# Transformer layer: causal attention and a top-2 routed expert feed-forward

A Trainium2 kernel in raw Bass, and a series of changes to it. Each change is traced through the code, then its result is given.

The kernel runs one transformer layer in phases: setup, projection, routing, attention, experts and output. Each phase gives each engine that it uses its own instruction stream inside a block, and counting semaphores order the streams. In attention, PE walks the `STEPS` of each of 16 groups, scalar writes exponentials into three `prob` sets, gpsimd masks the diagonal blocks, and PE sums the values into `ps_o`. Ring units, placed between the steps by `RING_PLACE`, find the row maxima of later groups and turn the finished heads. The output phase handles 32 tiles through four slots, adding the two weighted expert rows to the attention result before each tile is stored to `out`.

## The inputs

The reference program's inputs, by name, type and shape:

~~~text
L0_attn_idx: float32 [4, 1024, 256]
L0_attn_Wq: float32 [256, 256]
L0_attn_bq: float32 [256]
L0_attn_Wk: float32 [256, 256]
L0_attn_bk: float32 [256]
L0_attn_Wv: float32 [256, 256]
L0_attn_bv: float32 [256]
L0_attn_Wo: float32 [256, 256]
L0_attn_bo: float32 [256]
L0_ffn_Wr: float32 [256, 8]
L0_ffn_Wg: float32 [8, 256, 256]
L0_ffn_Wu: float32 [8, 256, 256]
L0_ffn_Wd: float32 [8, 256, 256]
~~~

## The kernel

This version passes the check below. Parts that the changes do not touch are left out, as marked.

~~~python
from contextlib import ExitStack
import numpy as np
import concourse.bass as bass
from concourse import mybir
F32 = mybir.dt.float32
F32R = mybir.dt.float32r
BF16 = mybir.dt.bfloat16
U32 = mybir.dt.uint32
ACT = mybir.ActivationFunctionType
ALU = mybir.AluOpType
AX = mybir.AxisListType
P = 128
B, T, C = 4, 1024, 256
H, D = 16, 16
E, I = 8, 256
EPS = 1e-5
LIMIT = 7.0
MASKED = -1e30
KC = C // P
TILES = B * T // P
SUP = 4
SW = SUP * P
NSUP = TILES // SUP
HG = 4
NG = H // HG
GROUPS = B * NG
GC = HG * D
QT = T // P
SCALE = 1.0 / D ** 0.5
VW = 32
Q_PARTS = [0, 0, 0, 1, 1, 2]
K_PARTS = [0, 1, 2, 0, 1, 0]
PR = D * len(Q_PARTS)
SR = PR + 3
STACKS = NG
MOE_UNROLL = 8
MOE_TILES = -(-((2 * B * T + E * (P - 1)) // P) // MOE_UNROLL) * MOE_UNROLL
ZERO_TILES = MOE_TILES // NSUP
ROW = C + 1
def wait(engine, semaphore, value):
    if isinstance(value, int) and value <= 0:
        return
    engine.wait_ge(semaphore, value)
def wait_alone(engine, semaphore, value, passed):
    if isinstance(value, int) and value <= 0:
        return
    engine.wait_ge(semaphore, value)
    engine.sem_inc(passed, 1)
def semaphores(nc, stack, names):
    return [stack.enter_context(nc.semaphore(n)) for n in names.split()]
def setup_phase(nc, m, a):
    with ExitStack() as stack:
        w_raw = stack.enter_context(nc.sbuf_tensor("w_raw", [P, KC, 4 * C + E], F32))
        loaded, built, hi_ready, lo_ready = semaphores(
            nc, stack, "weights_loaded constants_built weights_hi weights_lo")
        block = stack.enter_context(nc.Block())
        rows = lambda w: w.rearrange("(k p) c -> p k c", p=P)
        x_all = m["attn"][:].rearrange("p g t c -> p (g t c)").rearrange("p (n j c) -> p n j c", n=NSUP, j=SUP)
        x_view = a["x"].rearrange("b (n j p) c -> p (b n) j c", p=P, j=SUP)
        @block.sync
        def _(sp):
            for w, at in ((a["Wq"], 0), (a["Wk"], C), (a["Wv"], 2 * C), (a["Wr"], 3 * C), (a["Wo"], 3 * C + E)):
                sp.dma_start(w_raw[:, :, at:at + w.shape[1]], rows(w)).then_inc(loaded, 16)
            for n in range(2):
                sp.dma_start(x_all[:, n], x_view[:, n]).then_inc(m["x_loaded"][n], 16)
            for n, v in enumerate((a["bq"], a["bk"])):
                sp.dma_start(m["qk_bias"][:, n, :], v.rearrange("(k p) -> p k", p=P),
                             allow_slow_non_contiguous=True).then_inc(loaded, 16)
            for n, v in enumerate((a["bv"], a["bo"])):
                sp.dma_start(m["row_bias"][:, n, :], v.rearrange("(o c) -> o c", o=1).broadcast_to([P, C])).then_inc(loaded, 16)
        @block.scalar
        def _(act):
            act.wait_ge(loaded, 16 * 9)
            nc.scalar.activation(m["w_hi"][:], w_raw[:], ACT.Copy).then_inc(hi_ready, 1)
            act.wait_ge(lo_ready, 1)
        @block.vector
        def _(dve):
            nc.vector.memset(m["eps"][:], EPS)
            dve.wait_ge(hi_ready, 1)
            nc.vector.tensor_tensor(m["w_lo"][:], w_raw[:], m["w_hi"][:].bitcast(F32), ALU.subtract).then_inc(lo_ready, 1)
        @block.gpsimd
        def _(pool):
            zeros = nc.gpsimd.memset(m["ident"][:], 0.0)
            nc.gpsimd.memset(m["ident_b"][:], 0.0)
            nc.gpsimd.memset(m["mask_b"][:], 0.0).then_inc(built, 1)
            pool.wait_ge(built, 1)
            for t in (m["ident"], m["ident_b"]):
                nc.gpsimd.affine_select(out=t[:], in_=t[:], compare_op=ALU.not_equal, fill=1.0, base=0,
                                        pattern=[[-1, P]], channel_multiplier=1)
            nc.gpsimd.affine_select(out=m["mask_b"][:], in_=m["mask_b"][:], compare_op=ALU.is_ge, fill=MASKED,
                                    base=0, pattern=[[-1, P]], channel_multiplier=1)
            for par in range(2):
                nc.gpsimd.memset(m["v_ext"][:, par], 0.0).then_inc(built, 1)
            pool.wait_ge(built, 3)
            for par in range(2):
                nc.gpsimd.memset(m["v_ext"][:, par, :, :, D:D + 1], 1.0).then_inc(built, 1)
def project_phase(nc, m, x, xn_dram, parts_dram, slots_dram):
    with ExitStack() as stack:
        sb = lambda name, shape, dt=F32: stack.enter_context(nc.sbuf_tensor(name, shape, dt))
        ps = lambda name, shape: stack.enter_context(nc.psum_tensor(name, shape, F32))
# ... lines 101 to 111 left out
        zeros, spare = sb("zeros", [P, ZERO_TILES, ROW]), sb("spare", [P, MOE_TILES], U32)
        zeros_ready, zeroed, spare_ready = semaphores(nc, stack, "zeros_ready zeroed spare_ready")
        x_loaded = m["x_loaded"]
        xn_stored = semaphores(nc, stack, "xn_stored_even xn_stored_odd")
        stored = semaphores(nc, stack, "parts_stored_even parts_stored_odd")
        block = stack.enter_context(nc.Block())
        x_view = x.rearrange("b (n j p) c -> p (b n) j c", p=P, j=SUP)
# ... lines 119 to 121 left out
        PARTS_STORED = 16 * 3 * len(units)
        def rounds(engine, body):
            body(0, False)
            with engine.Fori(1, NSUP // 2 - 1) as it:
                body(it, False)
            body(NSUP // 2 - 1, True)
        @block.sync
        def _(sp):
            for n in range(2, NSUP):
                wait(sp, x_loaded[n % 2], 16 * (n // 2))
                sp.dma_start(x_all[:, n], x_view[:, n]).then_inc(x_loaded[n % 2], 16)
            def body(it, last):
                for par in range(2):
                    n = 2 * it + par
                    wait(sp, part2_ready, 4 * (n + 1))
                    for r in range(3):
                        for q, k in units:
                            sp.dma_start(parts_view[r, q, k, par][:, bass.ds(it, 1)],
                                         part[:, par, r, q, k].rearrange("p (o t) -> p o t", o=1)).then_inc(stored[par], 16)
            rounds(sp, body)
            for par in range(2):
                sp.wait_ge(xn_stored[par], 16 * NSUP // 2)
                sp.wait_ge(stored[par], PARTS_STORED * NSUP // 2)
        def root(n, par):
            nc.scalar.wait_ge(mv_ready, n + 1)
            nc.scalar.activation(std[:, par], mv[:, par, :, 1], ACT.Sqrt, bias=m["eps"][:, 0:1]).then_inc(std_ready, 1)
        @block.scalar
        def _(act):
            def hi(n, par):
                act.wait_ge(xt_in_psum, n + 1)
                wait(act, v_in_psum, SUP * (n - 1))
                nc.scalar.activation(xt_hi[:, par], ps_xt[:], ACT.Copy).then_inc(hi_ready, 1)
                act.dma_start(xn_view[:, bass.ds(n, 1)], xn[:, par:par + 1]).then_inc(xn_stored[par], 16)
            def body(it, last):
                for par in range(2):
                    n = 2 * it + par
                    if not last:
                        root(n + 2, par)
                    if not (last and par):
                        hi(n + 1, 1 - par)
                    for u, (q, k) in enumerate(units):
                        act.wait_ge(qk_in_psum, 4 * n + u + 1)
                        wait(act, stored[par], PARTS_STORED * it)
                        nc.scalar.activation(part[:, par, 0, q, k], ps_qk[:, q, k], ACT.Identity,
                                             bias=m["qk_bias"][:, q, k:k + 1]).then_inc(part0_ready, 1)
                        if u:
                            second_part(n, par, u - 1)
                    second_part(n, par, len(units) - 1)
# ... lines 170 to 178 left out
        def _(dve):
# ... lines 180 to 203 left out
            def body(it, last):
                for par in range(2):
# ... lines 206 to 208 left out
                    if not (last and par):
                        lo(n + 1, 1 - par)
                    if not last:
                        normalise(n + 2, par, it + 1)
                    for u, (q, k) in enumerate(units):
                        dve.wait_ge(part0_ready, 4 * n + u + 1)
                        wait(dve, part2_ready, 4 * (n - 1))
# ... lines 216 to 218 left out
                    for j in range(SUP):
                        dve.wait_ge(v_in_psum, SUP * n + j + 1)
                        nc.vector.tensor_tensor(
                            m["v_all"][:, bass.ds(NG * it, NG), SUP * par + j, :],
                            ps_v[:, j % 2, :C].rearrange("p (g c) -> p g c", g=NG),
                            m["row_bias"][:, 0].rearrange("p (g c) -> p g c", g=NG), ALU.add)
                        nc.vector.tensor_copy(m["logits"][:, SUP * n + j],
                                              ps_v[:, j % 2, C:C + E]).then_inc(v_ready, 1)
            for n in range(2):
                moments(n, n, 0)
            for n in range(2):
                normalise(n, n, 0)
            lo(0, 0)
            rounds(dve, body)
        @block.gpsimd
        def _(pool):
            nc.gpsimd.memset(m["k_stack"][PR:P], 1.0).then_inc(zeros_ready, 1)
            pool.wait_ge(zeros_ready, 1)
            nc.gpsimd.memset(zeros[:], 0.0).then_inc(zeros_ready, 1)
            nc.gpsimd.iota(m["token_row"][:], [[2 * P, TILES], [1, 2]], base=0, channel_multiplier=2)
            pool.wait_ge(zeros_ready, 2)
            nc.gpsimd.iota(spare[:], [[P, MOE_TILES]], base=2 * B * T, channel_multiplier=1).then_inc(zeros_ready, 1)
            pool.wait_ge(zeros_ready, 3)
            def body(it, last):
                for par in range(2):
                    n = 2 * it + par
                    wait_alone(pool, zeroed, 16 * n, m["passed"])
                    nc.gpsimd.tensor_copy(zeros[:, :, C:].bitcast(U32),
                                          spare[:, bass.ds(ZERO_TILES * n, ZERO_TILES)].rearrange("p (j o) -> p j o", o=1)).then_inc(spare_ready, 1)
                    wait_alone(pool, xn_ready, n + 1, m["passed"])
                    wait_alone(pool, spare_ready, n + 1, m["passed"])
                    pool.dma_start(slots_dram.rearrange("(i j p) c -> p i j c", p=P, j=ZERO_TILES)[:, bass.ds(n, 1)],
                                   zeros[:].rearrange("p (o j) c -> p o j c", o=1)).then_inc(zeroed, 16)
                    wait(pool, stored[par], PARTS_STORED * it)
                    for u, (q, k) in enumerate(units):
                        wait_alone(pool, part1_ready, 4 * n + u + 1, m["passed"])
                        nc.gpsimd.tensor_tensor(part[:, par, 2, q, k], rest[:, par, q, k], part[:, par, 1, q, k],
                                                ALU.subtract).then_inc(part2_ready, 1)
            rounds(pool, body)
            pool.wait_ge(zeroed, 16 * NSUP)
# ... lines 259 to 270 left out
            def body(it, last):
                for par in range(2):
                    n = 2 * it + par
                    if not (last and par):
                        transposes(n + 1, 1 - par)
                    pe.wait_ge(lo_ready, n + 1)
                    for u, (q, k) in enumerate(units):
                        wait(pe, rest_ready, 4 * n + u - 3)
                        terms = [(w, v, c) for c in range(KC) for w, v in passes(par)]
                        for i, (w, v, c) in enumerate(terms):
                            last_mm = nc.tensor.matmul(ps_qk[:, q, k], w[:, c, q * C + k * P:q * C + (k + 1) * P],
                                                       v[:, par, c], start=(i == 0), stop=(i == len(terms) - 1))
                        last_mm.then_inc(qk_in_psum, 1)
                    for j in range(SUP):
                        wait(pe, v_ready, SUP * n + j - 1)
                        for i, (w, v, c) in enumerate(terms):
                            last_mm = nc.tensor.matmul(ps_v[:, j % 2, :C + E], v[:, par, c, j * P:(j + 1) * P],
                                                       w[:, c, 2 * C:3 * C + E], start=(i == 0), stop=(i == len(terms) - 1))
                        last_mm.then_inc(v_in_psum, 1)
            transposes(0, 0)
            rounds(pe, body)
def route_phase(nc, m):
    with ExitStack() as stack:
        sb = lambda name, shape, dt=F32: stack.enter_context(nc.sbuf_tensor(name, shape, dt))
        ps = lambda name, shape: stack.enter_context(nc.psum_tensor(name, shape, F32))
# ... lines 296 to 309 left out
        def _(pool):
            nc.gpsimd.iota(order[:], [[0, TILES], [-1, E]], base=E, channel_multiplier=0,
                           allow_small_or_imprecise_dtypes=True).then_inc(built, 1)
            nc.gpsimd.iota(number[:], [[1, MOE_TILES], [0, E]], base=0, channel_multiplier=0,
                           allow_small_or_imprecise_dtypes=True).then_inc(built, 1)
            nc.gpsimd.memset(ones[:], 1.0).then_inc(built, 1)
            pool.wait_ge(built, 3)
            nc.gpsimd.affine_select(out=upper[:], in_=ones[:], compare_op=ALU.is_gt, fill=0.0, base=0,
                                    pattern=[[1, P]], channel_multiplier=-1).then_inc(built, 1)
        @block.scalar
        def _(act):
            act.wait_ge(gap_ready, 1)
            nc.scalar.activation(gap[:], gap[:], ACT.Exp).then_inc(exp_ready, 1)
        @block.tensor
        def _(pe):
            pe.wait_ge(built, 4)
            pe.wait_ge(chosen_ready, 1)
            nc.tensor.matmul(ps_rank[:], upper[:], chosen[:], start=True, stop=True)
            nc.tensor.matmul(ps_count[:], ones[:], chosen[:], start=True, stop=True).then_inc(counted, 1)
        @block.vector
        def _(dve):
            chain = [0]
            def link(ins):
                chain[0] += 1
                ins.then_inc(step, 1)
                dve.wait_ge(step, chain[0])
# ... lines 336 to 351 left out
            link(ts(total[:], gap[:], 1.0, None, ALU.add))
            link(nc.vector.reciprocal(m["weight"][:, 0], total[:]))
            link(tt(m["weight"][:, 1], gap[:], m["weight"][:, 0], ALU.mult))
            dve.wait_ge(counted, 1)
            link(nc.vector.tensor_copy(scan[:, 0], ps_count[:]))
            at, shift = 0, 1
            while shift < TILES:
                nc.vector.tensor_copy(scan[:, 1 - at, :shift], scan[:, at, :shift])
                link(tt(scan[:, 1 - at, shift:], scan[:, at, shift:], scan[:, at, :TILES - shift], ALU.add))
                at, shift = 1 - at, 2 * shift
            incl = scan[:, at]
            link(ts(need[:], incl[:, TILES - 1], 1.0 / P, (P - 1.0) / P - 0.498, ALU.mult, ALU.add))
            link(nc.vector.tensor_copy(need_int[:], need[:]))
            link(nc.vector.tensor_copy(need[:], need_int[:]))
            link(nc.vector.memset(start[:, 0], 0.0))
            link(nc.vector.tensor_copy(start[:, 0, 1:], need[:, :E - 1]))
            for n, shift in enumerate((1, 2, 4)):
                nc.vector.tensor_copy(start[:, n + 1, :shift], start[:, n, :shift])
                link(tt(start[:, n + 1, shift:], start[:, n, shift:], start[:, n, :E - shift], ALU.add))
            link(tt(t0[:], incl, ps_count[:], ALU.subtract))
            link(tt(t0[:], t0[:], ps_rank[:], ALU.add))
            link(ts(need[:], start[:, 3], float(P), None, ALU.mult))
            link(tt(t0[:], t0[:], per_expert(need[:], TILES), ALU.add))
            for n, mark in enumerate((first, second)):
                link(tt(left[:], t0[:], mark[:], ALU.mult))
                link(nc.vector.tensor_reduce(total[:], left[:], AX.X, ALU.add))
                link(nc.vector.tensor_copy(m["slot"][:, n], total[:]))
            link(tt(number[:], per_expert(start[:, 3], MOE_TILES), number[:], ALU.is_le))
            link(nc.vector.tensor_reduce(owner[:], number[:, :, 1:], AX.X, ALU.add))
            link(nc.vector.tensor_copy(m["owner"][:], owner[:]))
STEPS = [(half, i) for half in range(2) for i in [0, *range(max(4 * half, 1), 4 * half + 4), *range(1, 4 * half)]]
DIAGONAL = [s for s, (half, i) in enumerate(STEPS) if i >= 4 * half]
LAG = 2
P_SETS = 3
S_BANKS = 3
MAX_UNITS = [(j, h, n) for j in range(QT) for n in (4 if j < 2 else 2 if j < 4 else 1,) for h in range(0, HG, n)]
AHEAD = 3
ROWS_BEHIND = 16
RING = ([("max", 1, u) for u in range(AHEAD, ROWS_BEHIND)] + [("rows", 0, 0)]
        + [("max", 1, u) for u in range(ROWS_BEHIND, len(MAX_UNITS))] + [("turn", 1, 0)]
        + [("max", 2, u) for u in range(AHEAD)] + [("rows", 0, 1)])
def ring_places():
    def columns(r):
        if r[0] == "rows":
            return SW
        j, _, heads = MAX_UNITS[r[2]]
        return (j + 1) * P * heads + P
    step_width = [SW * (half + 1) - max(SW * half, P * i) + P for half, i in STEPS]
    head_places = [(s, h) for s in range(len(STEPS)) for h in range(HG)]
    units = RING[:RING.index(("turn", 1, 0))]
    total, all_time = sum(map(columns, units)), HG * sum(step_width)
    places, at, time = {}, 0, 0
    for n, r in enumerate(units):
        while at < len(head_places) - 1 and time * total < sum(map(columns, units[:n])) * all_time:
            time += step_width[head_places[at][0]]
            at += 1
        places[r] = head_places[at]
    return places
RING_PLACE = {r: "end" for r in RING}
RING_PLACE.update(ring_places())
RING_PLACE["turn", 1, 0] = (len(STEPS), "sums")
FIRST_RING = [("max", 0, u) for u in range(len(MAX_UNITS))] + [("turn", 0, 0)] + [("max", 1, u) for u in range(AHEAD)]
def attention_phase(nc, m, parts_dram, xn_dram, slots_dram):
    with ExitStack() as stack:
        sb = lambda name, shape, dt=F32: stack.enter_context(nc.sbuf_tensor(name, shape, dt))
        ps = lambda name, shape: stack.enter_context(nc.psum_tensor(name, shape, F32))
        prob, heads_out = sb("prob", [P, P_SETS, HG, SW]), sb("heads_out", [P, 2, SW])
        neg_max, max_part = sb("neg_max", [P, 2, HG, QT]), sb("max_part", [HG * QT, 2, 3, P], BF16)
        max_rest, recip = sb("max_rest", [HG * QT, 2, P]), sb("recip", [P, 2, 4, HG])
        ps_ring, ps_s, ps_o = ps("ps_ring", [P, 2, 1024]), ps("ps_s", [P, S_BANKS, SW]), ps("ps_o", [P, SW])
        (scores_done, exp_done, masked, values_done, ring_done, ring_free, split, split_ready, copied, recip_ready,
         v_ready) = semaphores(nc, stack, "scores_done exp_done masked values_done ring_done ring_free "
                               "split split_ready heads_copied recip_ready v_ext_ready")
        loaded = semaphores(nc, stack, "stack_loaded_even stack_loaded_odd")
        max_loaded = semaphores(nc, stack, "max_loaded_even max_loaded_odd")
        rows, row_slot = sb("rows", [P, 2, 2, 2, ROW]), sb("row_slot", [P, 2, 2, 2], U32)
        rows_loaded = semaphores(nc, stack, "rows_loaded_even rows_loaded_odd")
        scattered = semaphores(nc, stack, "scattered_even scattered_odd")
# ... lines 430 to 434 left out
        LOADS = 16 * 2 * len(Q_PARTS)
        NS = len(STEPS)
        def rounds(engine, body):
            with engine.Fori(0, B - 1) as it:
                for g in range(NG):
                    body(NG * it + g, it, g, False)
            for g in range(NG):
                body(NG * (B - 1) + g, B - 1, g, True)
        def group_pairs(it, g):
            return NG // 2 * it + g // 2
# ... lines 445 to 452 left out
        def score_bank(s, h):
            return (HG * s + h) % S_BANKS
# ... lines 455 to 459 left out
        def _(sp):
            def load(n, g, buf):
                for which, (stk, parts) in enumerate(((q_stack, Q_PARTS), (k_stack, K_PARTS))):
                    for r, part in enumerate(parts):
                        sp.dma_start(stk[D * r:D * (r + 1), buf], view[which, part, n]).then_inc(loaded[g % 2], 16)
            def max_rows(k2, g):
                sp.wait_ge(split_ready, k2)
# ... lines 467 to 469 left out
            def load_rows(n, it, g):
                wait_alone(sp, rows_free, n + 1, m["passed"])
                for which in range(2):
                    sp.dma_start(rows[:, g % 2:g % 2 + 1, :, which, :C], rows_view[:, bass.ds(n, 1)]).then_inc(rows_loaded[g % 2], 16)
            for n in range(2):
                load(n, n, n)
            load_rows(0, 0, 0)
            max_rows(1, 0)
            def body(n, it, g, last):
                if not (last and g + 2 >= NG):
                    sp.wait_ge(scores_done, len(STEPS) * HG * n + 1)
                    load(n + 2, g, (g + 2) % STACKS)
                if not (last and g + 1 >= NG):
                    load_rows(n + 1, it, g + 1)
                    max_rows(n + 2, g + 1)
            rounds(sp, body)
        @block.gpsimd
        def _(pool):
            def values(n, g):
                nc.gpsimd.tensor_copy(v_ext[:, g % 2, :, :, :D],
                                      m["v_all"][:, n].rearrange("p k (h d) -> p k h d", h=HG)).then_inc(v_ready, 1)
            values(0, 0)
            pool.sem_inc(rows_free, 2)
            def scatter(n, it, g):
                nc.gpsimd.tensor_copy(row_slot[:, g % 2], m["slot"][:, :, bass.ds(2 * n, 2)]).then_inc(slot_copied, 1)
                nc.gpsimd.tensor_copy(rows[:, g % 2, :, :, C:].bitcast(U32).rearrange("p j w o -> p j (w o)"),
                                      m["token_row"][:, bass.ds(2 * n, 2), :]).then_inc(slot_copied, 1)
                pool.wait_ge(slot_copied, 2 * n + 2)
                wait_alone(pool, rows_loaded[g % 2], 32 * (group_pairs(it, g) + 1), m["passed"])
                for j in range(2):
                    for which in range(2):
                        nc.gpsimd.indirect_dma_start(
                            slots_dram, bass.IndirectOffsetOnAxis(ap=row_slot[:, g % 2, which, j:j + 1], axis=0),
                            rows[:, g % 2, j, which], None).then_inc(scattered[g % 2], 16)
            def body(n, it, g, last):
                for d, s in enumerate(DIAGONAL):
                    wait_alone(pool, exp_done, S_BANKS + HG * (NS * n + s + 1), m["passed"])
                    block_ = prob[:, s % P_SETS, :, :P]
                    nc.gpsimd.affine_select(out=block_, in_=block_, compare_op=ALU.is_ge, fill=0.0, base=0,
                                            pattern=[[0, HG], [1, P]], channel_multiplier=-1).then_inc(masked, 1)
                    if d == 1 and not (last and g + 1 >= NG):
                        pool.wait_ge(values_done, P_SETS + NS * n)
                        values(n + 1, g + 1)
                    if d == 2:
                        scatter(n, it, g)
                wait_alone(pool, scattered[g % 2], 64 * (group_pairs(it, g) + 1), m["passed"])
                pool.sem_inc(rows_free, 1)
            rounds(pool, body)
        @block.scalar
        def _(act):
            act.sem_inc(exp_done, S_BANKS)
            act.sem_inc(copied, 1)
            def copy_out(n, g, half, at):
                act.wait_ge(values_done, P_SETS + NS * n + (4, NS)[half])
                act.wait_ge(ring_done, at - len(RING))
                nc.scalar.activation(heads_out[:, half], ps_o[:], ACT.Copy).then_inc(copied, 1)
            def body(n, it, g, last):
                for s in range(NS):
                    for h in range(HG):
                        _, w = width(s)
                        U = HG * (NS * n + s) + h
                        act.wait_ge(scores_done, U + 1)
                        if h == 0:
                            act.wait_ge(values_done, NS * n + s + 1)
                        nc.scalar.activation(prob[:, s % P_SETS, h, :w], ps_s[:, score_bank(s, h), :w], ACT.Exp,
                                             scale=SCALE).then_inc(exp_done, 1)
                        if (s, h) == (6, 0):
                            copy_out(n, g, 0, len(FIRST_RING) + len(RING) * n)
                copy_out(n, g, 1, len(FIRST_RING) + len(RING) * n)
            rounds(act, body)
        @block.vector
        def _(dve):
            def ring(unit, n, it, g, at, slot):
                kind, ahead, u = unit
                dve.wait_ge(ring_done, at + 1)
                gg = g + ahead
                if kind == "max":
# ... lines 547 to 578 left out
            def body(n, it, g, last):
                for r, at, slot in ring_units(it, g, last):
                    ring(r, n, it, g, at, slot)
            rounds(dve, body)
        @block.tensor
        def _(pe):
            def ring(unit, n, it, g, at, slot):
                kind, ahead, u = unit
                gg = g + ahead
                if kind == "turn":
                    wait(pe, ring_free, at)
                    nc.tensor.transpose(ps_ring[:HG * QT, slot, :P], neg_max[:, gg % 2].rearrange("p h j -> p (h j)"),
                                        m["ident"][:]).then_inc(ring_done, 1)
                    return
                wait(pe, ring_free, at - 1)
                if kind == "rows":
                    pe.wait_ge(copied, 2 * n + u + 2)
# ... lines 596 to 601 left out
                if u == 0:
                    pe.wait_ge(loaded[gg % 2], LOADS * (group_pairs(it, gg) + 1))
                buf = gg % STACKS
                stride = P if heads == 4 and j == 0 else 256 if heads == 4 else 512
# ... lines 606 to 621 left out
            def scores(n, it, g, s, h):
                half, i = STEPS[s]
                first, w = width(s)
                U = HG * (NS * n + s) + h
# ... lines 626 to 630 left out
            def sums(n, g, s):
                half, i = STEPS[s]
                first, w = width(s)
                pe.wait_ge(exp_done, S_BANKS + HG * (NS * n + s + 1))
                if s in DIAGONAL:
                    pe.wait_ge(masked, len(DIAGONAL) * n + DIAGONAL.index(s) + 1)
                if i == 0:
                    pe.wait_ge(copied, 2 * n + half + 1)
                if s == 0:
                    pe.wait_ge(v_ready, n + 1)
# ... lines 641 to 645 left out
            def body(n, it, g, last):
                places = {}
                for r, at, slot in ring_units(it, g, last):
                    places.setdefault(RING_PLACE[r], []).append((r, at, slot))
                def ring_behind(place):
                    for r, at, slot in places.get(place, []):
                        ring(r, n, it, g, at, slot)
                for s in range(NS + LAG):
                    if s < NS:
                        for h in range(HG):
                            scores(n, it, g, s, h)
                            ring_behind((s, h))
                    if s >= LAG:
                        sums(n, g, s - LAG)
                        ring_behind((s, "sums"))
                ring_behind("end")
            rounds(pe, body)
def expert_phase(nc, m, a, slots_dram, y_dram):
    with ExitStack() as stack:
        sb = lambda name, shape, dt=F32: stack.enter_context(nc.sbuf_tensor(name, shape, dt))
        ps = lambda name, shape: stack.enter_context(nc.psum_tensor(name, shape, F32))
        W = 2 * I + C
# ... lines 668 to 681 left out
        ROUNDS = MOE_TILES // MOE_UNROLL
        TURN, GU, HT, DOWN = 1, 2, 3, 4
        def rounds(engine, body):
            body(0, lambda k: 0 <= k)
            with engine.Fori(1, ROUNDS) as it:
                body(it, lambda k: True)
            body(ROUNDS, lambda k: k < MOE_TILES)
        def tiles(it, valid):
            for r in range(MOE_UNROLL):
                k = MOE_UNROLL * it + r
                ok = (lambda back, k=k: valid(k - back) if isinstance(k, int) else True)
                yield k, r, ok
        @block.sync
        def _(sp):
            for e in range(E):
                wait(sp, w_lo_ready, e - 1)
                for w, at in ((a["Wg"], 0), (a["Wu"], I), (a["Wd"], 2 * I)):
                    sp.dma_start(w_raw[:, e % 2, :, at:at + I], w[e].rearrange("(c p) i -> p c i", p=P)).then_inc(w_loaded[e % 2], 16)
            def body(it, valid):
                for k, r, ok in tiles(it, valid):
                    if ok(0):
                        wait(sp, y_sent[r], 16 * it)
                        sp.dma_start(x_in[:, r:r + 1], x_view[:, bass.ds(k, 1)]).then_inc(x_loaded[r], 16)
            rounds(sp, body)
        @block.scalar
        def _(act):
            for e in range(E):
                act.wait_ge(w_loaded[e % 2], 48 * (e // 2 + 1))
                nc.scalar.activation(w_hi[:, e], w_raw[:, e % 2], ACT.Copy).then_inc(w_hi_ready, 1)
            def body(it, valid):
                for k, r, ok in tiles(it, valid):
# ... lines 713 to 736 left out
        def _(pool):
            def body(it, valid):
                for k, r, ok in tiles(it, valid):
                    if ok(GU):
                        j, q = k - GU, (r - GU) % 2
                        wait_alone(pool, gate_ready, j + 1, m["passed"])
                        wait_alone(pool, inner_ready, j - 1, m["passed"])
                        nc.gpsimd.tensor_scalar(clipped[:, q], gate[:, q], LIMIT, -LIMIT, ALU.min, ALU.max).then_inc(clip_ready, 1)
                    if ok(DOWN + 1):
                        j, rj = k - DOWN - 1, (r - DOWN - 1) % MOE_UNROLL
                        wait_alone(pool, y_copied, j + 1, m["passed"])
                        nc.gpsimd.indirect_dma_start(
                            y_dram, bass.IndirectOffsetOnAxis(ap=x_in[:, rj, C:].bitcast(U32), axis=0),
                            y_out[:, rj], None).then_inc(y_sent[rj], 16)
            rounds(pool, body)
            for r in range(MOE_UNROLL):
                pool.wait_ge(y_sent[r], 16 * ROUNDS)
        @block.vector
        def _(dve):
            for e in range(E):
                dve.wait_ge(w_hi_ready, e + 1)
                nc.vector.tensor_tensor(w_lo[:, e], w_raw[:, e % 2], w_hi[:, e].bitcast(F32), ALU.subtract).then_inc(w_lo_ready, 1)
            def body(it, valid):
                for k, r, ok in tiles(it, valid):
                    if ok(TURN):
                        j, q = k - TURN, (r - TURN) % 2
                        dve.wait_ge(x_hi, j + 1)
                        nc.vector.tensor_tensor(xt_lo[:, q], ps_xt[:, q, :C].rearrange("p (c t) -> p c t", c=KC),
                                                xt_hi[:, q].bitcast(F32), ALU.subtract).then_inc(x_lo, 1)
                    if ok(HT):
                        j, q = k - HT, (r - HT) % 2
                        dve.wait_ge(h_hi, j + 1)
                        nc.vector.tensor_tensor(ht_lo[:, q], ps_ht[:, q, :C].rearrange("p (c t) -> p c t", c=KC),
                                                ht_hi[:, q].bitcast(F32), ALU.subtract).then_inc(h_lo, 1)
                    if ok(GU):
                        j, q = k - GU, (r - GU) % 2
                        dve.wait_ge(clip_ready, j + 1)
                        wait(dve, h_turned, j - 1)
                        nc.vector.tensor_tensor(inner[:, q], ps_gu[:, q, I:], clipped[:, q], ALU.mult).then_inc(inner_ready, 1)
            rounds(dve, body)
# ... lines 777 to 820 left out
def output_phase(nc, m, x, y_dram, out):
    with ExitStack() as stack:
        sb = lambda name, shape, dt=F32: stack.enter_context(nc.sbuf_tensor(name, shape, dt))
        ps = lambda name, shape: stack.enter_context(nc.psum_tensor(name, shape, F32))
        RU = 4
        x_in, biased, heads, both, first, two, result = (sb(n, [P, RU, C]) for n in (
            "res_in", "biased", "heads", "both", "first_y", "two", "result"))
        y_in = sb("y_in", [P, RU, 2, C])
        a_hi, a_lo = (sb(n, [P, 2, KC, P], F32R) for n in ("a_hi", "a_lo"))
        ps_at, ps_z = (ps(n, [P, 2, 512]) for n in ("ps_at", "ps_z"))
        (heads_ready, turned, hi_ready, lo_ready, projected, biased_ready, both_ready, first_ready, two_ready,
         result_ready) = semaphores(nc, stack, "heads_ready heads_turned a_hi_ready a_lo_ready projected biased_ready "
                                    "both_ready first_ready two_ready result_ready")
        loaded = semaphores(nc, stack, " ".join(f"tile_loaded_{r}" for r in range(RU)))
        stored = semaphores(nc, stack, " ".join(f"out_stored_{r}" for r in range(RU)))
        block = stack.enter_context(nc.Block())
        x_view = x.rearrange("b (j p) c -> p (b j) c", p=P)
        y_view = y_dram[:2 * B * T].rearrange("(t p w) c -> p t w c", p=P, w=2)
        out_view = out.rearrange("b (j p) c -> p (b j) c", p=P)
        WO = 3 * C + E
        LOADED = 32
        def rounds(engine, body):
            body(0)
            with engine.Fori(1, TILES // RU) as it:
                body(it)
        def tiles(it):
            for r in range(RU):
                yield RU * it + r, r
        @block.sync
        def _(sp):
            def body(it):
                for t, r in tiles(it):
                    wait(sp, result_ready, t - RU + 1)
                    sp.dma_start(x_in[:, r:r + 1], x_view[:, bass.ds(t, 1)]).then_inc(loaded[r], 16)
                    sp.dma_start(y_in[:, r:r + 1], y_view[:, bass.ds(t, 1)]).then_inc(loaded[r], 16)
                    if not isinstance(t, int) or t >= RU - 1:
                        store(t - RU + 1, (r + 1) % RU)
            def store(t, r):
                sp.wait_ge(result_ready, t + 1)
                sp.dma_start(out_view[:, bass.ds(t, 1)], result[:, r:r + 1]).then_inc(stored[r], 16)
            rounds(sp, body)
            for t in range(TILES - RU + 1, TILES):
                store(t, t % RU)
            for r in range(RU):
                sp.wait_ge(stored[r], 16 * TILES // RU)
        @block.gpsimd
        def _(pool):
            def finish(t, r, it):
                wait_alone(pool, two_ready, t + 1, m["passed"])
                pool.wait_ge(first_ready, t + 1)
                wait(pool, stored[r], 16 * it)
                nc.gpsimd.tensor_tensor(result[:, r], two[:, r], first[:, r], ALU.add).then_inc(result_ready, 1)
            def body(it):
                for t, r in tiles(it):
                    wait_alone(pool, loaded[r], LOADED * (it + 1), m["passed"])
                    wait(pool, both_ready, t - RU + 1)
                    nc.gpsimd.tensor_tensor(biased[:, r], x_in[:, r], m["row_bias"][:, 1], ALU.add).then_inc(biased_ready, 1)
                    if r or not isinstance(it, int):
                        finish(t - 1, (r - 1) % RU, it if r else it - 1)
            rounds(pool, body)
            finish(TILES - 1, RU - 1, TILES // RU - 1)
        @block.scalar
        def _(act):
            def body(it):
                for t, r in tiles(it):
                    wait(act, turned, t - RU + 1)
                    nc.scalar.activation(heads[:, r].rearrange("p (g c) -> p g c", g=NG), m["attn"][:, :, t],
                                         ACT.Copy).then_inc(heads_ready, 1)
                    act.wait_ge(loaded[r], LOADED * (it + 1))
                    wait(act, result_ready, t - RU + 1)
                    nc.scalar.activation(first[:, r], y_in[:, r, 0], ACT.Copy,
                                         scale=m["weight"][:, 0, bass.ds(t, 1)]).then_inc(first_ready, 1)
                    act.wait_ge(turned, t + 1)
                    wait(act, projected, t - 1)
                    nc.scalar.activation(a_hi[:, r % 2], ps_at[:, r % 2, :C].rearrange("p (c t) -> p c t", c=KC),
                                         ACT.Copy).then_inc(hi_ready, 1)
            rounds(act, body)
        @block.vector
        def _(dve):
            def low(t, r):
# ... lines 901 to 903 left out
            def add(t, r, it):
# ... lines 905 to 907 left out
                dve.wait_ge(both_ready, t + 1)
                dve.wait_ge(loaded[r], LOADED * (it + 1))
                wait(dve, result_ready, t - RU + 1)
                nc.vector.scalar_tensor_tensor(out=two[:, r], in0=y_in[:, r, 1], scalar=m["weight"][:, 1, bass.ds(t, 1)],
                                               in1=both[:, r], op0=ALU.mult, op1=ALU.add).then_inc(two_ready, 1)
            def body(it):
                for t, r in tiles(it):
                    low(t, r)
                    if r or not isinstance(it, int):
                        add(t - 1, (r - 1) % RU, it if r else it - 1)
# ... lines 918 to 920 left out
        def _(pe):
            terms = [(w, v, c) for c in range(KC) for w, v in ((m["w_hi"], a_hi), (m["w_hi"], a_lo), (m["w_lo"], a_hi))]
            def turn(t, r):
                pe.wait_ge(heads_ready, t + 1)
                wait(pe, lo_ready, t - 1)
# ... lines 926 to 934 left out
            def body(it):
                for t, r in tiles(it):
                    turn(t, r)
                    if r or not isinstance(it, int):
                        project(t - 1, (r - 1) % RU)
            rounds(pe, body)
            project(TILES - 1, RU - 1)
def program(nc, a, out):
    xn_dram = nc.dram_tensor("xn_scratch", (B * T, C), F32, kind="Internal").ap()
    parts_dram = nc.dram_tensor("parts_scratch", (3, 2, B, C, T), BF16, kind="Internal").ap()
    slots_dram = nc.dram_tensor("slots_scratch", (MOE_TILES * P, ROW), F32, kind="Internal").ap()
    y_dram = nc.dram_tensor("y_scratch", (2 * B * T + MOE_TILES * P, C), F32, kind="Internal").ap()
    with ExitStack() as stack:
# ... lines 948 to 955 left out
        m = {n: stack.enter_context(nc.sbuf_tensor(n, sh, dt)) for n, (sh, dt) in shapes.items()}
        m["x_loaded"] = semaphores(nc, stack, "x_loaded_even x_loaded_odd")
        m["passed"] = stack.enter_context(nc.semaphore("passed"))
        with ExitStack() as stack2:
            more = {"v_all": ([P, GROUPS, QT, GC], F32), "v_ext": ([P, 2, QT, HG, VW], F32),
                    "k_stack": ([P, STACKS, HG, T], BF16)}
            m.update({n: stack2.enter_context(nc.sbuf_tensor(n, sh, dt)) for n, (sh, dt) in more.items()})
# ... lines 963 to 965 left out
            with ExitStack() as stack3:
                more = {"q_stack": ([P, STACKS, HG, T], BF16)}
                m.update({n: stack3.enter_context(nc.sbuf_tensor(n, sh, dt)) for n, (sh, dt) in more.items()})
# ... lines 969 to 971 left out
NAMES = {"x": "L0_attn_idx", "Wq": "L0_attn_Wq", "bq": "L0_attn_bq", "Wk": "L0_attn_Wk", "bk": "L0_attn_bk",
         "Wv": "L0_attn_Wv", "bv": "L0_attn_bv", "Wo": "L0_attn_Wo", "bo": "L0_attn_bo", "Wr": "L0_ffn_Wr",
         "Wg": "L0_ffn_Wg", "Wu": "L0_ffn_Wu", "Wd": "L0_ffn_Wd"}
def kernel(**inputs):
# ... lines 976 to 979 left out
    for short, name in NAMES.items():
        v = np.ascontiguousarray(inputs[name])
        arrays[f"in_{short}"] = v
        a[short] = nc.dram_tensor(f"in_{short}", v.shape, mybir.dt.from_np(v.dtype), kind="ExternalInput").ap()
    out = nc.dram_tensor("out", (B, T, C), F32, kind="ExternalOutput").ap()
# ... lines 985 to 987 left out
~~~

## The check

Each version is built for the chip and then run in the instruction-level simulator with its race detector on. The run must end, and the outputs must be finite and agree with the reference within bounds. A version can fail by a data race (a PSUM bank conflict among them), a semaphore race, a deadlock, NaN or inf, wrong values, a read of memory that it has not written, or a refusal by the build. The simulator fills memory that was never written with NaN and refuses most reads of bytes that still belong to an earlier tile.

## Change 1, to the kernel above

This one passes the check and is taken as given; some later changes start from it.

~~~diff
--- before.py
+++ after.py
@@ -385,30 +385,16 @@
 P_SETS = 3
 S_BANKS = 3
 MAX_UNITS = [(j, h, n) for j in range(QT) for n in (4 if j < 2 else 2 if j < 4 else 1,) for h in range(0, HG, n)]
-AHEAD = 3
-ROWS_BEHIND = 16
-RING = ([("max", 1, u) for u in range(AHEAD, ROWS_BEHIND)] + [("rows", 0, 0)]
-        + [("max", 1, u) for u in range(ROWS_BEHIND, len(MAX_UNITS))] + [("turn", 1, 0)]
+AHEAD = 4
+RING = ([("max", 1, u) for u in range(AHEAD, 14)] + [("rows", 0, 0)]
+        + [("max", 1, u) for u in range(14, len(MAX_UNITS))] + [("turn", 1, 0)]
         + [("max", 2, u) for u in range(AHEAD)] + [("rows", 0, 1)])
-def ring_places():
-    def columns(r):
-        if r[0] == "rows":
-            return SW
-        j, _, heads = MAX_UNITS[r[2]]
-        return (j + 1) * P * heads + P
-    step_width = [SW * (half + 1) - max(SW * half, P * i) + P for half, i in STEPS]
-    head_places = [(s, h) for s in range(len(STEPS)) for h in range(HG)]
-    units = RING[:RING.index(("turn", 1, 0))]
-    total, all_time = sum(map(columns, units)), HG * sum(step_width)
-    places, at, time = {}, 0, 0
-    for n, r in enumerate(units):
-        while at < len(head_places) - 1 and time * total < sum(map(columns, units[:n])) * all_time:
-            time += step_width[head_places[at][0]]
-            at += 1
-        places[r] = head_places[at]
-    return places
+BEFORE_ROWS = RING.index(("rows", 0, 0))
+ROWS_PLACE = 14
 RING_PLACE = {r: "end" for r in RING}
-RING_PLACE.update(ring_places())
+for v, r in enumerate(RING[:RING.index(("turn", 1, 0))]):
+    v += ROWS_PLACE - BEFORE_ROWS if v >= BEFORE_ROWS else 0
+    RING_PLACE[r] = (v // 2, 2 * (v % 2) + 1)
 RING_PLACE["turn", 1, 0] = (len(STEPS), "sums")
 FIRST_RING = [("max", 0, u) for u in range(len(MAX_UNITS))] + [("turn", 0, 0)] + [("max", 1, u) for u in range(AHEAD)]
 def attention_phase(nc, m, parts_dram, xn_dram, slots_dram):
@@ -853,16 +839,7 @@
                     wait(sp, result_ready, t - RU + 1)
                     sp.dma_start(x_in[:, r:r + 1], x_view[:, bass.ds(t, 1)]).then_inc(loaded[r], 16)
                     sp.dma_start(y_in[:, r:r + 1], y_view[:, bass.ds(t, 1)]).then_inc(loaded[r], 16)
-                    if not isinstance(t, int) or t >= RU - 1:
-                        store(t - RU + 1, (r + 1) % RU)
-            def store(t, r):
-                sp.wait_ge(result_ready, t + 1)
-                sp.dma_start(out_view[:, bass.ds(t, 1)], result[:, r:r + 1]).then_inc(stored[r], 16)
             rounds(sp, body)
-            for t in range(TILES - RU + 1, TILES):
-                store(t, t % RU)
-            for r in range(RU):
-                sp.wait_ge(stored[r], 16 * TILES // RU)
         @block.gpsimd
         def _(pool):
             def finish(t, r, it):
@@ -870,6 +847,8 @@
                 pool.wait_ge(first_ready, t + 1)
                 wait(pool, stored[r], 16 * it)
                 nc.gpsimd.tensor_tensor(result[:, r], two[:, r], first[:, r], ALU.add).then_inc(result_ready, 1)
+                pool.wait_ge(result_ready, t + 1)
+                pool.dma_start(out_view[:, bass.ds(t, 1)], result[:, r:r + 1]).then_inc(stored[r], 16)
             def body(it):
                 for t, r in tiles(it):
                     wait_alone(pool, loaded[r], LOADED * (it + 1), m["passed"])
~~~

## Change 2, to the kernel above

~~~diff
--- before.py
+++ after.py
@@ -379,7 +379,7 @@
             link(tt(number[:], per_expert(start[:, 3], MOE_TILES), number[:], ALU.is_le))
             link(nc.vector.tensor_reduce(owner[:], number[:, :, 1:], AX.X, ALU.add))
             link(nc.vector.tensor_copy(m["owner"][:], owner[:]))
-STEPS = [(half, i) for half in range(2) for i in [0, *range(max(4 * half, 1), 4 * half + 4), *range(1, 4 * half)]]
+STEPS = [(half, i) for half in range(2) for i in range(4 * (half + 1))]
 DIAGONAL = [s for s, (half, i) in enumerate(STEPS) if i >= 4 * half]
 LAG = 2
 P_SETS = 3
~~~

This change lists `STEPS` in ascending `i` within each half, which moves the diagonal steps of the second half to its end. Two things are to be checked: whether `("rows", 0, 0)`, where `ring_places` now puts it, comes late enough for its `copied` wait to be met, and whether the `masked` counts from gpsimd still match the `DIAGONAL` steps that `sums` waits for.

In `ring_places` the 13 max units before `("rows", 0, 0)` hold 11904 of 19072 columns, and the steps take 4 × 6144 = 24576, so the unit falls where time first reaches 15340. Steps 0 to 6 now take 4 × (640 + 512 + 384 + 256 + 3 × 640) = 14848, and one head of step 7 brings 15488: the place is (7, 1). Its wait is `copied` at 2n + 2. Scalar supplies that after (6, 0), once `values_done` covers steps 0 to 3, which PE sums by pass 5. PE's sums of step 4, still (1, 0), wait for the same count in pass 6, so the wait at (7, 1) is already met.

`DIAGONAL` becomes [0, 1, 2, 3, 8, 9, 10, 11], again eight entries. gpsimd walks it in order and raises `masked` once per entry, reaching 8n + d + 1 at entry d; `sums` waits for exactly that through `DIAGONAL.index(s)`. Each mask follows `exp_done` at 3 + 4(12n + s + 1), all four heads of step s. `values` and `scatter` stay on steps 1 and 2.

Verdict: it passes the check.

Result: the version passed the check.

## Change 3, on top of change 1

~~~diff
--- before.py
+++ after.py
@@ -379,7 +379,7 @@
             link(tt(number[:], per_expert(start[:, 3], MOE_TILES), number[:], ALU.is_le))
             link(nc.vector.tensor_reduce(owner[:], number[:, :, 1:], AX.X, ALU.add))
             link(nc.vector.tensor_copy(m["owner"][:], owner[:]))
-STEPS = [(half, i) for half in range(2) for i in [0, *range(max(4 * half, 1), 4 * half + 4), *range(1, 4 * half)]]
+STEPS = [(half, i) for half in range(2) for i in range(4 * (half + 1))]
 DIAGONAL = [s for s, (half, i) in enumerate(STEPS) if i >= 4 * half]
 LAG = 2
 P_SETS = 3
@@ -858,6 +858,8 @@
                         finish(t - 1, (r - 1) % RU, it if r else it - 1)
             rounds(pool, body)
             finish(TILES - 1, RU - 1, TILES // RU - 1)
+            for r in range(RU):
+                pool.wait_ge(stored[r], 16 * TILES // RU)
         @block.scalar
         def _(act):
             def body(it):
~~~

This change lists `STEPS` in ascending `i` within each half and makes gpsimd wait for all of `stored` at the end of `output_phase`. Two things are to be checked: whether `exp_done`, `masked`, `values_done` and `copied` still order `prob` and `ps_o` under the new step order, and whether each `stored[r]` reaches exactly the count `16 * TILES // RU` that the new waits name.

The counts go by position s, and `i == 0` still stands at positions 0 and 4. gpsimd masks a diagonal set of `prob` after `exp_done` reaches 3 + 4(12n + s + 1). `sums` waits for that count and, on steps 0 to 3 and now 8 to 11, for `masked` at 8n + `DIAGONAL.index(s)` + 1, which gpsimd reaches by walking the same list. Scalar refills the set at step s + 3 only at `values_done` 12n + s + 4, which with the offset `P_SETS` of 3 means step s.

For `ps_o`, `copied` starts at 1. Step 4 waits for 2n + 2, given by the half-0 copy after `values_done` 3 + 12n + 4. The next group's step 0 waits for 2n + 3, given after 3 + 12n + 12. The first copy stands behind (6, 0), whose scores PE issues before the sums of step 4, so no circle closes.

`finish` runs for tiles 0 to 30 inside `body` and for 31 after it. Each of four slots issues eight stores: 8 × 16 = 128 = `16 * TILES // RU`, all issued before the new waits.

Verdict: it passes the check.

Result: the version passed the check.

## Change 4, on top of change 3

~~~diff
--- before.py
+++ after.py
@@ -379,7 +379,7 @@
             link(tt(number[:], per_expert(start[:, 3], MOE_TILES), number[:], ALU.is_le))
             link(nc.vector.tensor_reduce(owner[:], number[:, :, 1:], AX.X, ALU.add))
             link(nc.vector.tensor_copy(m["owner"][:], owner[:]))
-STEPS = [(half, i) for half in range(2) for i in range(4 * (half + 1))]
+STEPS = [(half, i) for half in range(2) for i in [0, *range(max(4 * half, 1), 4 * half + 4), *range(1, 4 * half)]]
 DIAGONAL = [s for s, (half, i) in enumerate(STEPS) if i >= 4 * half]
 LAG = 2
 P_SETS = 3
@@ -839,7 +839,16 @@
                     wait(sp, result_ready, t - RU + 1)
                     sp.dma_start(x_in[:, r:r + 1], x_view[:, bass.ds(t, 1)]).then_inc(loaded[r], 16)
                     sp.dma_start(y_in[:, r:r + 1], y_view[:, bass.ds(t, 1)]).then_inc(loaded[r], 16)
+                    if not isinstance(t, int) or t >= RU - 1:
+                        store(t - RU + 1, (r + 1) % RU)
+            def store(t, r):
+                sp.wait_ge(result_ready, t + 1)
+                sp.dma_start(out_view[:, bass.ds(t, 1)], result[:, r:r + 1]).then_inc(stored[r], 16)
             rounds(sp, body)
+            for t in range(TILES - RU + 1, TILES):
+                store(t, t % RU)
+            for r in range(RU):
+                sp.wait_ge(stored[r], 16 * TILES // RU)
         @block.gpsimd
         def _(pool):
             def finish(t, r, it):
@@ -847,8 +856,6 @@
                 pool.wait_ge(first_ready, t + 1)
                 wait(pool, stored[r], 16 * it)
                 nc.gpsimd.tensor_tensor(result[:, r], two[:, r], first[:, r], ALU.add).then_inc(result_ready, 1)
-                pool.wait_ge(result_ready, t + 1)
-                pool.dma_start(out_view[:, bass.ds(t, 1)], result[:, r:r + 1]).then_inc(stored[r], 16)
             def body(it):
                 for t, r in tiles(it):
                     wait_alone(pool, loaded[r], LOADED * (it + 1), m["passed"])
~~~

This change restores the earlier `STEPS` order and moves the output stores from `finish` back to the sync queue, keeping gpsimd's closing waits on `stored`. Two things are to be checked: whether the fixed `RING_PLACE` entries let the `copied` and `ring_done` waits be met under this order, and whether the sync stores raise every `stored[r]` as far as both engines wait for, without a cycle through `result_ready`.

`RING_PLACE` takes only `len(STEPS)` = 12 from the order, for the turn. Its units stand at rising places (0, 1) to (4, 3) and (7, 1) to (11, 1), so PE meets them in list order. Steps 0 and 4 have `i == 0` in this order too, and the sums of step 4, in pass 6, wait for `copied` at 2n + 2, which `("rows", 0, 0)` asks for again at (7, 1). `("rows", 0, 1)` at "end" asks for 2n + 3; that copy follows the sums of step 11, issued in pass 13. `copy_out` needs `ring_done` at 25n + 2, while 27 + 25n units, four fewer for group 15, precede group n's list.

At tile t sync issues the loads, then `store(t - RU + 1, ...)` waits for `result_ready` at t - 2. gpsimd finishes tile t - 3 after biasing t - 2, whose loads went out two turns earlier; its `stored` wait needs the store of t - 7, issued at turn t - 4. No cycle forms. The rounds store tiles 0 to 28 and the closing loop 29 to 31: eight per slot, 128. gpsimd's closing waits stand behind its last `finish`, so they hold up no sum.

Verdict: it passes the check.

Result: the version passed the check.

## Change 5, on top of change 1

~~~diff
--- before.py
+++ after.py
@@ -839,7 +839,16 @@
                     wait(sp, result_ready, t - RU + 1)
                     sp.dma_start(x_in[:, r:r + 1], x_view[:, bass.ds(t, 1)]).then_inc(loaded[r], 16)
                     sp.dma_start(y_in[:, r:r + 1], y_view[:, bass.ds(t, 1)]).then_inc(loaded[r], 16)
+                    if not isinstance(t, int) or t >= RU - 1:
+                        store(t - RU + 1, (r + 1) % RU)
+            def store(t, r):
+                sp.wait_ge(result_ready, t + 1)
+                sp.dma_start(out_view[:, bass.ds(t, 1)], result[:, r:r + 1]).then_inc(stored[r], 16)
             rounds(sp, body)
+            for t in range(TILES - RU + 1, TILES):
+                store(t, t % RU)
+            for r in range(RU):
+                sp.wait_ge(stored[r], 16 * TILES // RU)
         @block.gpsimd
         def _(pool):
             def finish(t, r, it):
@@ -847,8 +856,6 @@
                 pool.wait_ge(first_ready, t + 1)
                 wait(pool, stored[r], 16 * it)
                 nc.gpsimd.tensor_tensor(result[:, r], two[:, r], first[:, r], ALU.add).then_inc(result_ready, 1)
-                pool.wait_ge(result_ready, t + 1)
-                pool.dma_start(out_view[:, bass.ds(t, 1)], result[:, r:r + 1]).then_inc(stored[r], 16)
             def body(it):
                 for t, r in tiles(it):
                     wait_alone(pool, loaded[r], LOADED * (it + 1), m["passed"])
~~~

This change moves the output stores from `finish` on gpsimd back to the sync queue, three tiles behind the loads, with closing waits on `stored`. Two things are to be checked: whether the sync waits on `result_ready` and the gpsimd waits on `loaded` and `stored` form no cycle, and whether the stores in the rounds and the closing loop cover each tile of `out` once from the right `result` slot.

At tile t the sync queue waits for `result_ready` at t - 3, issues both loads, and then in `store(t - RU + 1, (r + 1) % RU)` waits for `result_ready` at t - 2, which is tile t - 3 finished. gpsimd finishes t - 3 after biasing t - 2, and vector's `add` of t - 3 follows its `low` of t - 2. The loads of t - 2 were issued two turns earlier. The wait on `stored[r]` in `finish` asks for the slot's previous store, tile t - 7, which sync issued at turn t - 4. Each sync wait points to an earlier turn of gpsimd, and each gpsimd wait on `loaded` or `stored` to the same or an earlier turn of sync, so no cycle closes.

In round 0 the test `t >= RU - 1` lets only t = 3 store, tile 0. The loop carries on to t = 31, tile 28, and `range(TILES - RU + 1, TILES)` adds 29, 30 and 31: 32 tiles, each once. The slot (r + 1) % 4 equals (t - 3) % 4, where `finish` put that tile, and `store` reads it only after its `result_ready` count. Eight stores per slot give 128, the value that the closing waits name.

Verdict: it passes the check.

Result: the version passed the check.
